# A change to a kernel

A Trainium2 kernel in raw Bass. Each change is traced through the code before it is run; then its result is given, and at the end why.

## The inputs

The reference program's inputs, by name, type and shape:

~~~text
r_user_dense: float32 [2048, 25]
r_user_id: int32 [2048]
r_item_id: int32 [2048]
r_item_category: int32 [2048]
r_item_dur_bkt: int32 [2048]
r_item_dense: float32 [2048, 3]
r_history_seq: int32 [2048, 200]
L0_rec_user_W: float32 [25000, 64]
L0_rec_item_W: float32 [62500, 64]
L0_rec_cat_W: float32 [1000, 16]
L0_rec_dur_W: float32 [20, 8]
L0_rec_hist_W: float32 [62501, 64]
L0_rec_aW0: float32 [256, 64]
L0_rec_ab0: float32 [64]
L0_rec_aW1: float32 [64, 32]
L0_rec_ab1: float32 [32]
L0_rec_aW2: float32 [32, 1]
L0_rec_ab2: float32 [1]
L0_rec_mW0: float32 [244, 256]
L0_rec_mb0: float32 [256]
L0_rec_mW1: float32 [256, 128]
L0_rec_mb1: float32 [128]
L0_rec_mW2: float32 [128, 1]
L0_rec_mb2: float32 [1]
~~~

## The kernel

This version passes the check below. Parts that the changes do not touch are left out, as marked.

~~~python
from contextlib import ExitStack
import concourse.bass as bass
from concourse import mybir
F32 = mybir.dt.float32
I32 = mybir.dt.int32
ALU = mybir.AluOpType
ACT = mybir.ActivationFunctionType
AX = mybir.AxisListType
P = 128
SLOTS = 8
PAIRS = SLOTS // 2
MASKED = -1.0e9
ABSENT = -3.0e9
MIN_CHUNKS = 2
PAD_KEY = 0.25
def build(nc, a, out):
    B, L = a["history"].shape
    LAST = a["hist_W"].shape[0] - 1
    D = a["hist_W"].shape[1]
    G = B // P
    MAXC = L // SLOTS
    T = G * MAXC + 2
    LAST_KEY = -(LAST + 1.0)
    DUMMY = 4
    NK = (G * MAXC + MAXC) * SLOTS
    NU, NI = a["user_W"].shape[0], a["item_W"].shape[0]
    NC_, DC = a["cat_W"].shape
    ND, DD = a["dur_W"].shape
    H1, H2 = a["aW1"].shape
    FU, FI = a["user_dense"].shape[1], a["item_dense"].shape[1]
    M0, M1 = a["mW1"].shape
    X_USER, X_ITEM, X_UD = 0, D, 2 * D
    M_CAT, M_UD = 2 * D, 2 * D + DC + DD
    X_ID = X_UD + FU
    X_POOL = X_ID + FI
    XW = X_POOL + D
    XB = XW - P
    NV = -(-NC_ // P)
    KC = NC_ // NV
    CD = 32
    BF16 = mybir.dt.bfloat16
    N = PAIRS * P
    AW = D + 1
# ... lines 44 to 46 left out
    with ctx:
        def sb(name, shape, dt=F32):
            return ctx.enter_context(nc.sbuf_tensor(name, shape, dt))
        def psum(name, shape):
            return ctx.enter_context(nc.psum_tensor(name, shape, F32))
        def sem(name):
            return ctx.enter_context(nc.semaphore(name))
# ... lines 54 to 67 left out
        gathers_to = sb("gathers_to", [1, T], I32)
# ... lines 69 to 78 left out
        picked = sb("picked", [P, 4, G, G])
        dense_nat = sb("dense_nat", [P, G, FU + FI])
        dense_pick = sb("dense_pick", [P, FU + FI, G])
        probs_pick = sb("probs_pick", [P, G, G])
        probs_nat = sb("probs_nat", [P, G])
        wrap_ids = sb("wrap_ids", [P, 4, G])
        scratch = sb("scratch", [P, G * L])
        in_range = scratch[:, :].rearrange("p (g l) -> p g l", g=G)
        wide = scratch[:, 0:4 * N].rearrange("p (r k n) -> p r k n", r=2, k=2)
        row_count = sb("row_count", [P, G])
        max_col = sb("max_col", [G, 1])
        chunks_i = sb("chunks_i", [G, 1], I32)
        chunks_i2 = sb("chunks_i2", [G, 1], I32)
        chunks_f = sb("chunks_f", [G, 1])
        plan = sb("plan", [1, 64], I32)
        ident = sb("ident", [P, P])
        scan = sb("scan", [G, 2 * G + 1])
        key = sb("key", [P, L])
# ... lines 97 to 125 left out
        x_pe = sb("x_pe", [P, XW])
        xT = sb("xT", [P, 2 * P])
# ... lines 128 to 148 left out
        hl2 = sb("hl2", [H2, 2, N])
        vocab = sb("vocab", [P, NV + 1])
        tab = sb("tab", [P, NV + 1, CD])
        tab_parts = sb("tab_parts", [P, NV + 1, 3 * CD], BF16)
        tab_part = sb("tab_part", [P, NV + 1, CD])
        tab_rest = sb("tab_rest", [P, NV + 1, CD])
        hot = sb("hot", [P, NV + 1, N], BF16)
        cd_T = sb("cd_T", [3 * CD, (G + 1) * P])
        mw_cd = sb("mw_cd", [3 * CD, M0])
        mw0 = sb("mw0", [P, 2, M0])
        mw1 = sb("mw1", [P, 2, M1])
        mw2 = sb("mw2", [P, 1])
        mb0 = sb("mb0", [P, 2])
        mb1 = sb("mb1", [P, 1])
        mb2 = sb("mb2", [P, 1])
        psT = psum("psT", [P, 512])
        psL1 = psum("psL1", [P, 512])
        psL2 = psum("psL2", [P, 512])
        psS = psum("psS", [P, 512])
        psX = psum("psX", [P, 512])
        psM0 = psum("psM0", [P, 512])
# ... lines 170 to 173 left out
        slots_ready = sem("slots_ready")
# ... lines 175 to 178 left out
        hist0_gathered = sem("hist0_gathered")
# ... lines 180 to 184 left out
        pool_zeroed = sem("pool_zeroed")
# ... lines 186 to 198 left out
        last_l3 = sem("last_l3")
        tables_loaded = sem("tables_loaded")
        mlp_loaded = sem("mlp_loaded")
        ids_wide = sem("ids_wide")
        wide_kept = sem("wide_kept")
        hot_ready = sem("hot_ready")
        cd_summed = sem("cd_summed")
        cd_kept = sem("cd_kept")
        dense_step = sem("dense_step")
        plan_ready = sem("plan_ready")
        w_ready = sem("w_ready")
        sorted_ = sem("sorted_")
        sorting = sem("sorting")
        sort_chain = sem("sort_chain")
        prep_step = sem("prep_step")
# ... lines 214 to 234 left out
        xT_done = sem("xT_done")
        xT_ready = sem("xT_ready")
# ... lines 237 to 244 left out
        def grouped(ap):
            return ap.rearrange("(p g) f -> p g f", g=G)
        def load_chunks(eng, g):
            return eng.value_load(plan[0:1, bass.ds(g, 1)], min_val=MIN_CHUNKS, max_val=MAXC)
        def load_before(eng, g):
            return eng.value_load(plan[0:1, bass.ds(g + 32, 1)], min_val=0, max_val=G * MAXC)
        turned = (psT, psX, psM0, psM1)
        last_ps = (psL1, psY)
        block = ctx.enter_context(nc.Block())
        N_CONST, N_WEIGHT, N_DENSE, N_TABLE, N_MLP = 4, 22, 2, 3, 12
        @block.sync
        def _(sp):
            for k in range(4):
                part = slice(k * (G // 4), (k + 1) * (G // 4))
                sp.dma_start(hist_nat[:, part, :], grouped(a["history"])[:, part, :]).then_inc(hist_loaded[k], 16)
            sp.dma_start(lanes[:, :], a["lanes"]).then_inc(consts_loaded, 16)
            sp.dma_start(ident[:, :], a["ident"]).then_inc(consts_loaded, 16)
            sp.dma_start(scan[:, :], a["scan"]).then_inc(consts_loaded, 16)
            sp.dma_start(starts[:, :], a["starts"]).then_inc(consts_loaded, 16)
            sp.dma_start(vocab[:, :], a["vocab"]).then_inc(tables_loaded, 16)
            sp.dma_start(dense_nat[:, :, 0:FU], grouped(a["user_dense"])).then_inc(dense_loaded, 16)
            sp.dma_start(dense_nat[:, :, FU:FU + FI], grouped(a["item_dense"])).then_inc(dense_loaded, 16)
            sp.wait_ge(slots_ready, 2)
            total = sp.value_load(plan[0:1, 32 + G:33 + G], min_val=G * MIN_CHUNKS, max_val=G * MAXC)
            halves = sp.snap((total + 1) // 2)
            for p in range(2):
                sp.wait_ge(sorted_, p + 1)
                sp.dma_start(idx[p][:, :], rows_all[:, p * SLOTS:(p + 1) * SLOTS]).then_inc(idx_loaded[p], 16)
            with sp.Fori(0, halves) as i:
                for p in range(2):
                    count = sp.value_load(gathers_to[0:1, bass.ds(i * 2 + p, 1)], min_val=1, max_val=T * SLOTS)
                    sp.wait_ge(gathered[p], count * 16)
                    sp.sem_inc(landed, 1)
                    sp.wait_ge(sorted_, i * 2 + (3 + p))
                    sp.dma_start(idx[p][:, :], rows_all[:, bass.ds(i * (2 * SLOTS) + (2 + p) * SLOTS, SLOTS)]
                                 ).then_inc(idx_loaded[p], 16)
            sp.sem_inc(landed, 1)
            last = sp.snap(halves * 16 + 16)
            for p in range(2):
                sp.wait_ge(idx_loaded[p], last)
            sp.wait_ge(probs_ready, 2)
            sp.dma_start(out.rearrange("(p g) -> p g", g=G), probs_nat[:, :]).then_inc(stored, 16)
            sp.wait_ge(stored, 16)
        @block.gpsimd
        def _(pool):
            def rows(table, ids, dst):
                return pool.indirect_dma_start(
                    out=dst, out_offset=None, in_=table, in_offset=bass.IndirectOffsetOnAxis(ap=ids, axis=0))
            def slot_row(p, j):
                rows(a["hist_W"], idx[p][:, j:j + 1], hist_in[:, p, j, :]).then_inc(gathered[p], 16)
            pool.memset(vals_all[:, :], LAST_KEY)
            pool.memset(rows_x[:, :, :, :], 1.0)
            pool.memset(hist_in[:, :, :, :], 0.0)
            pool.memset(hist_ids[:, G, :], LAST).then_inc(pool_zeroed, 1)
            pool.wait_ge(pool_zeroed, 1)
            pool.wait_ge(ranks_ready, 1)
            EARLY = 4
            def history(g):
                rows(a["history"], hist_row[:, g:g + 1], hist_ids[:, g, :]
                     ).then_inc(hist_gathered if g else hist0_gathered, 16)
            for g in range(EARLY):
                history(g)
            pool.wait_ge(ids_ready, 1)
            for g in range(G):
                rows(a["item_W"], row_ids[:, 1, g:g + 1], x_all[:, g + 1, X_ITEM:X_ITEM + D]).then_inc(emb_gathered, 16)
            for g in range(EARLY, G):
                history(g)
            for g in range(G):
                rows(a["user_W"], row_ids[:, 0, g:g + 1], x_all[:, g + 1, X_USER:X_USER + D]).then_inc(side_gathered, 16)
            pool.wait_ge(plan_ready, 1)
            pool.wait_ge(zeroed, 1)
            pool.wait_ge(slots_ready, 2)
            total = pool.value_load(plan[0:1, 32 + G:33 + G], min_val=G * MIN_CHUNKS, max_val=G * MAXC)
            with pool.Fori(0, pool.snap((total + 1) // 2)) as i:
# ... lines 319 to 332 left out
        def _(act):
# ... lines 334 to 339 left out
            def load(dst, src):
                act.dma_start(dst, src).then_inc(weights_loaded, 16)
                return 1
# ... lines 343 to 360 left out
            act.dma_start(tab[0:KC, 0:NV, 0:DC], a["cat_W"].rearrange("(k p) f -> p k f", p=KC)
                          ).then_inc(tables_loaded, 16)
            act.dma_start(tab[0:ND, NV, DC:DC + DD], a["dur_W"]).then_inc(tables_loaded, 16)
            mlp_loads = [(mw_cd[k * CD:k * CD + DC + DD, :], a["mW0"][M_CAT:M_UD, :]) for k in range(3)]
            mlp_loads += [(mw0[:, 0, :], a["mW0"][0:P, :]), (mw0[0:XB, 1, :], a["mW0"][M_UD:M_UD + XB, :])]
# ... lines 366 to 372 left out
            assert len(mlp_loads) == N_MLP
            act.sem_inc(copied, 4)
            act.wait_ge(weights_loaded, 16 * n)
            act.wait_ge(setup_pe, 3)
            act.activation(bias_last[:, :], psM0[0:D, 0:1], ACT.Identity, bias=b0[0:D, :]).then_inc(bias_read, 1)
            def keep_wide(r):
                act.wait_ge(ids_wide, r + 1)
                if r >= 2:
                    act.wait_ge(hot_ready, r - 1)
                act.activation(wide[:, r % 2, 0, :], psL1[:, :], ACT.Copy)
                act.activation(wide[:, r % 2, 1, :], psL2[:, :], ACT.Copy).then_inc(wide_kept, 1)
            def keep_cd(r):
                act.wait_ge(cd_summed, r + 1)
                act.activation(cd_T[:, P + r * N:P + (r + 1) * N], psM0[0:3 * CD, :], ACT.Copy).then_inc(cd_kept, 1)
            keep_wide(0)
            keep_wide(1)
            keep_cd(0)
            for r in range(G // 4):
                act.wait_ge(item_turned, r + 1)
                act.activation(itemT[0:D, r * N:(r + 1) * N], turned[r][0:D, :], ACT.Copy).then_inc(item_kept, 1)
            for k in range(G // 4 + 1):
                if k < G // 4:
                    act.wait_ge(last_l1, k + 1)
# ... lines 396 to 399 left out
                if k >= 1:
                    act.wait_ge(last_l2, k)
                    if k >= 3:
                        act.wait_ge(last_l3, k - 2)
                    act.activation(hl2[:, (k - 1) % 2, :], psL2[0:H2, :], ACT.Relu, bias=b1[0:H2, :]
                                   ).then_inc(last_h2, 1)
            keep_cd(1)
            keep_wide(2)
            keep_wide(3)
            keep_cd(2)
            keep_cd(3)
            act.wait_ge(mlp_loaded, 16 * N_MLP)
            def mlp_parts(slot, g1):
                def rows():
                    act.wait_ge(x_ready, g1)
                    act.wait_ge(dense_step, slot * 2 + 1)
                    act.activation(x_pe[:, :], x_all[:, slot, :] if isinstance(slot, int)
                                   else x_all[:, bass.ds(slot, 1), :].rearrange("p o f -> p (o f)"),
                                   ACT.Copy).then_inc(x_copied, 1)
                def transposed_rows():
                    act.wait_ge(xT_done, g1)
                    act.activation(xT[:, 0:P], psX[:, 0:P], ACT.Copy)
                    act.activation(xT[0:XB, P:2 * P], psX[0:XB, P:2 * P], ACT.Copy).then_inc(xT_ready, 1)
                def layer0():
                    act.wait_ge(m0_done, g1)
                    act.activation(m0[:, 0:P], psM0[:, 0:P], ACT.Relu, bias=mb0[:, 0:1])
                    act.activation(m0[:, P:2 * P], psM0[:, P:2 * P], ACT.Relu, bias=mb0[:, 1:2]
                                   ).then_inc(m0_ready, 1)
                def layer1():
                    act.wait_ge(m1_done, g1)
                    act.activation(m1[:, :], psM1[:, 0:P], ACT.Relu, bias=mb1[:, :]).then_inc(m1_ready, 1)
                def logit():
                    act.wait_ge(y_done, g1)
                    dst = logits[:, slot:slot + 1] if isinstance(slot, int) else logits[:, bass.ds(slot, 1)]
                    act.activation(dst, psY[:, 0:1], ACT.Copy).then_inc(y_read, 1)
                return rows, transposed_rows, layer0, layer1, logit
            none = [lambda: None] * 5
            act.sem_inc(weighted, 1)
            act.wait_ge(side_gathered, 16 * G)
            act.wait_ge(pool_zeroed, 1)
            def rows_of(half):
                if isinstance(half, int):
                    return hist_in[:, half, :, :], rows_x[:, half, 0:SLOTS, 0:D]
                return (hist_in[:, bass.ds(half, 1), :, :].rearrange("p o j d -> p (o j) d"),
                        rows_x[:, bass.ds(half, 1), 0:SLOTS, 0:D].rearrange("p o j d -> p (o j) d"))
            def copy_hist(half):
                act.activation(hist_pe[:, :].rearrange("p (j d) -> p j d", d=D), rows_of(half)[0], ACT.Copy
                               ).then_inc(copied, 1)
            def copy_rows(half):
                src, dst = rows_of(half)
                act.activation(dst, src, ACT.Copy).then_inc(copied, 1)
            act.wait_ge(landed, 1)
            copy_hist(0)
            copy_rows(0)
            act.wait_ge(transposed, 1)
            act.activation(hT[:, :], psT[:, :], ACT.Copy).then_inc(hT_ready, 1)
            def chunk(t, mlp=none):
                rows, transposed_rows, layer0, layer1, logit = mlp
# ... lines 458 to 462 left out
                act.wait_ge(l1_done, t + 1)
                act.activation(h1[:, :], psL1[:, :], ACT.Relu, bias=b0[:, :]).then_inc(h1_ready, 1)
                act.wait_ge(pooled, t + 2)
                copy_rows(other)
                transposed_rows()
                act.wait_ge(transposed, t + 2)
                act.activation(hT[:, :], psT[:, :], ACT.Copy).then_inc(hT_ready, 1)
                act.wait_ge(l2_done, t + 1)
                act.activation(h2[:, :], psL2[:, 0:N // 2], ACT.Relu, bias=b1[:, :]).then_inc(h2_ready, 1)
                layer0()
                layer1()
# ... lines 474 to 490 left out
        def _(pe):
            pe.wait_ge(consts_loaded, 16 * N_CONST)
            pe.wait_ge(counts_ready, 1)
            pe.transpose(psX[0:G, 0:P], rank_count[:, :], ident[:, :]).then_inc(setup_pe, 1)
            pe.wait_ge(chunks_ready, 1)
            pe.matmul(psX[0:1, P:P + 2 * G + 1], chunks_f[:, :], scan[:, :], start=True, stop=True
                      )
            pe.matmul(psX[0:G, 2 * P:2 * P + 1], scan[:, G:2 * G], chunks_f[:, :], start=True, stop=True
                      ).then_inc(setup_pe, 1)
            pe.wait_ge(slots_ready, 1)
            pe.matmul(psM1[0:1, 0:T], ones[:, :], in_group[:, :], start=True, stop=True).then_inc(slots_summed, 1)
            pe.wait_ge(w_ready, 1)
            pe.matmul(psM0[0:D, 0:1], w_hist[0:D, 0:D], last_col[:, :], start=True, stop=True
                      ).then_inc(setup_pe, 1)
            def widen(r):
                if r:
                    pe.wait_ge(wide_kept, r)
                for q in range(4):
                    g = 4 * r + q
                    pe.matmul(psL1[:, q * P:(q + 1) * P], rank_rows[:, 2, g:g + 1].broadcast_to([P, P]), ident[:, :],
                              start=True, stop=True)
                    ins = pe.matmul(psL2[:, q * P:(q + 1) * P], rank_rows[:, 3, g:g + 1].broadcast_to([P, P]),
                                    ident[:, :], start=True, stop=True)
                ins.then_inc(ids_wide, 1)
            def look_up(r):
                pe.wait_ge(hot_ready, r + 1)
                if r:
                    pe.wait_ge(cd_kept, r)
                for k in range(NV + 1):
                    rows = KC if k < NV else ND
                    ins = pe.matmul(psM0[0:3 * CD, :], tab_parts[0:rows, k, :], hot[0:rows, k, :],
                                    start=(k == 0), stop=(k == NV))
                ins.then_inc(cd_summed, 1)
            pe.wait_ge(ids_ready, 1)
            widen(0)
            widen(1)
            look_up(0)
            pe.wait_ge(cd_kept, 1)
            pe.wait_ge(emb_gathered, 16 * G)
            pe.wait_ge(bias_read, 1)
            pe.wait_ge(slots_ready, 2)
            for r in range(G // 4):
                for q in range(4):
                    ins = pe.transpose(turned[r][0:D, q * P:(q + 1) * P], x_all[:, 4 * r + q + 1, X_ITEM:X_ITEM + D],
                                       ident[:, :])
                ins.then_inc(item_turned, 1)
            pe.wait_ge(wide_kept, 2)
            for k in range(G // 4 + 2):
                if k < G // 4:
# ... lines 540 to 542 left out
                    pe.matmul(last_ps[k % 2][0:D, :], w_last[:, :], itemT[0:D, k * N:(k + 1) * N],
                              start=True, stop=True).then_inc(last_l1, 1)
                if 0 <= k - 1 < G // 4:
                    pe.wait_ge(last_h1, k)
                    if k >= 2:
                        pe.wait_ge(last_h2, k - 1)
                    pe.matmul(psL2[0:H2, :], w1[0:D, 0:H2], hl1[:, (k - 1) % 2, :], start=True, stop=True
                              ).then_inc(last_l2, 1)
                if k >= 2:
                    pe.wait_ge(last_h2, k - 1)
                    for q in range(4):
                        b = 16 + 4 * (k - 2) + q
                        ins = pe.matmul(psS[:, b:b + 1], hl2[:, (k - 2) % 2, q * P:(q + 1) * P], w2[0:H2, 0:1],
                                        start=True, stop=True)
                    ins.then_inc(last_l3, 1)
            pe.wait_ge(item_low, G // 4)
            look_up(1)
            widen(2)
            widen(3)
            look_up(2)
            look_up(3)
            pe.wait_ge(mlp_loaded, 16 * N_MLP)
            pe.wait_ge(cd_kept, G // 4)
            def transpose_rows():
                for q in range(PAIRS):
                    ins = pe.transpose(psT[:, q * P:(q + 1) * P], hist_pe[:, q * P:(q + 1) * P], ident[:, :])
                ins.then_inc(transposed, 1)
            def mlp_parts(slot, g1):
                def rows():
                    pe.wait_ge(x_copied, g1)
                    pe.transpose(psX[:, 0:P], x_pe[:, 0:P], ident[:, :])
                    pe.transpose(psX[0:XB, P:2 * P], x_pe[:, P:XW], ident[:, :]).then_inc(xT_done, 1)
                def layer0():
                    pe.wait_ge(xT_ready, g1)
                    for h in range(2):
                        pe.matmul(psM0[:, h * P:(h + 1) * P], mw0[:, 0, h * P:(h + 1) * P], xT[:, 0:P],
                                  start=True, stop=False)
                        pe.matmul(psM0[:, h * P:(h + 1) * P], mw0[0:XB, 1, h * P:(h + 1) * P],
                                  xT[0:XB, P:2 * P], start=False, stop=False)
                        ins = pe.matmul(psM0[:, h * P:(h + 1) * P], mw_cd[:, h * P:(h + 1) * P],
                                        cd_T[:, bass.ds(slot * P, P)], start=False, stop=True)
                    ins.then_inc(m0_done, 1)
                def layer1():
                    pe.wait_ge(m0_ready, g1)
                    for h in range(2):
                        ins = pe.matmul(psM1[:, 0:P], mw1[:, h, :], m0[:, h * P:(h + 1) * P],
                                        start=(h == 0), stop=(h == 1))
                    ins.then_inc(m1_done, 1)
                def logit():
                    pe.wait_ge(m1_ready, g1)
                    pe.matmul(psY[:, 0:1], m1[:, :], mw2[:, :], start=True, stop=True).then_inc(y_done, 1)
                return rows, layer0, layer1, logit
            none = [lambda: None] * 4
            def chunk(t, item, mlp=none):
# ... lines 597 to 601 left out
                pe.wait_ge(pT_ready, t + 1)
                pe.matmul(psL1[:, :], w_prod[:, :], pT[:, :], start=False, stop=True).then_inc(l1_done, 1)
                rows()
                pe.wait_ge(copied, t * 2 + 7)
                transpose_rows()
                pe.wait_ge(h1_ready, t + 1)
                for u in range(2):
                    ins = pe.matmul(psL2[u * 2 * H2:(u + 1) * 2 * H2, 0:2 * P], w1[:, :],
                                    h1[:, u * 2 * P:(u + 1) * 2 * P], start=True, stop=True)
                ins.then_inc(l2_done, 1)
                layer0()
                pe.wait_ge(h2_ready, t + 1)
                pe.wait_ge(scores_read, t + 1)
                for q in range(2):
                    dst = psS[:, 0:SLOTS].rearrange("p (u q e) -> p u q e", u=2, q=2)[:, :, q, :]
                    ins = pe.matmul(dst, h2[:, q * P:(q + 1) * P],
                                    w2[:, :].rearrange("p (u e) -> p u e", u=2), start=True, stop=True)
                ins.then_inc(scored, 1)
                layer1()
                logit()
# ... lines 622 to 635 left out
        def _(dve):
            step = [0]
            def chain(ins):
                step[0] += 1
                ins.then_inc(setup_dve, 1)
                dve.wait_ge(setup_dve, step[0])
            dve.memset(x_all[:, 0, :], 0.0)
            dve.memset(e9[:, :], 1.0)
            dve.memset(ones[:, :], 1.0)
            dve.memset(neg_max[:, :], 0.0)
            for w in (w_hist, w_diff, w_prod, w1, w2, mw_cd):
                dve.memset(w[:, :], 0.0)
            dve.memset(cd_T[:, 0:P], 0.0)
            dve.memset(tab[:, :, :], 0.0)
            dve.memset(last_row[:, D:AW], 1.0)
            dve.memset(logits[:, :], 0.0)
            dve.memset(plan[:, :], DUMMY)
            dve.memset(last_score[:, G:G + 1], 0.0).then_inc(zeroed, 1)
            dve.wait_ge(zeroed, 1)
            for k in range(4):
                part = slice(k * (G // 4), (k + 1) * (G // 4))
                dve.wait_ge(hist_loaded[k], 16)
                chain(dve.tensor_scalar(in_range[:, part, :], hist_nat[:, part, :], float(LAST), None, ALU.is_lt))
                ins = dve.tensor_reduce(row_count[:, part], in_range[:, part, :], AX.X, ALU.add)
            chain(ins)
            dve.wait_ge(consts_loaded, 16 * N_CONST)
# ... lines 662 to 699 left out
            chain(dve.tensor_copy(plan[:, 0:G], psX[0:1, P:P + G]))
            dve.tensor_copy(plan[:, 32:33 + G], psX[0:1, P + G:P + 2 * G + 1]).then_inc(plan_ready, 1)
            dve.wait_ge(plan_ready, 1)
            chain(dve.tensor_scalar(before_slots[:, :], psX[0:G, 2 * P:2 * P + 1], float(SLOTS), None, ALU.mult))
# ... lines 704 to 706 left out
            chain(dve.tensor_scalar(in_group[:, :], in_group[:, :], 0.0, float(SLOTS), ALU.max, ALU.min))
            dve.tensor_tensor(in_group[:, :], in_group[:, :], in_later[:, :], ALU.add).then_inc(slots_ready, 1)
            dve.wait_ge(slots_summed, 1)
            chain(dve.tensor_scalar(slots_of[:, :], psM1[0:1, 0:T], 1.0, None, ALU.max))
            dve.sem_inc(slots_ready, 1)
            PREP = 8
            def prepare(g, n0):
                ids = hist_ids[:, bass.ds(g, 1), :].rearrange("p o l -> p (o l)")
                dve.wait_ge(prep_step, n0)
                dve.tensor_scalar(key_wrap[:, :], ids, 0.0, float(LAST + 1), ALU.is_lt, ALU.mult
                                  ).then_inc(prep_step, 1)
                dve.wait_ge(prep_step, n0 + 1)
                dve.tensor_tensor(key_row[:, :], ids, key_wrap[:, :], ALU.add).then_inc(prep_step, 1)
                dve.wait_ge(prep_step, n0 + 2)
                dve.tensor_scalar(key_wrap[:, :], key_row[:, :], 0.0, float(LAST), ALU.max, ALU.min
                                  ).then_inc(prep_step, 1)
                dve.wait_ge(prep_step, n0 + 3)
                dve.tensor_scalar(key_row[:, :], key_wrap[:, :], -1.0, -1.0, ALU.mult, ALU.add
                                  ).then_inc(prep_step, 1)
                dve.tensor_scalar(pen_pad[:, :], ids, 0.0, PAD_KEY, ALU.is_equal, ALU.mult
                                  ).then_inc(prep_step, 1)
                dve.wait_ge(prep_step, n0 + 5)
                dve.tensor_tensor(key[:, :], key_row[:, :], pen_pad[:, :], ALU.add).then_inc(prep_step, 1)
                dve.wait_ge(prep_step, n0 + 6)
                dve.tensor_scalar(key_row[:, :], key[:, :], LAST_KEY, None, ALU.is_le).then_inc(prep_step, 1)
                dve.wait_ge(prep_step, n0 + 7)
                dve.tensor_reduce(n_last[:, bass.ds(g, 1)], key_row[:, :], AX.X, ALU.add).then_inc(prep_step, 1)
            def sort_step(k):
                flat = bass.ds(k * SLOTS, SLOTS)
                dve.max(top8[:, :], key[:, :]).then_inc(sort_chain, 1)
                dve.wait_ge(sort_chain, k * 3 + 1)
                dve.tensor_scalar(rows_all[:, flat], top8[:, :], -1.0, -1.0, ALU.mult, ALU.add
                                  ).then_inc(sorted_, 1)
                dve.tensor_scalar(vals_all[:, flat], top8[:, :], 1.0, None, ALU.mult).then_inc(sort_chain, 1)
                dve.match_replace(key[:, :], top8[:, :], key[:, :], LAST_KEY).then_inc(sort_chain, 1)
                dve.wait_ge(sort_chain, k * 3 + 3)
                dve.sem_inc(sorting, 1)
# ... lines 744 to 756 left out
            START = 4
            def start_score(g, n0):
                n = n_last[:, bass.ds(g, 1)]
                dve.tensor_scalar(has_last[:, :], n, 0.0, None, ALU.is_gt).then_inc(prep_step, 1)
                dve.wait_ge(prep_step, n0 + 1)
                dve.tensor_scalar(has_pen[:, :], has_last[:, :], -ABSENT, ABSENT, ALU.mult, ALU.add
                                  ).then_inc(prep_step, 1)
                dve.tensor_tensor(last_kept[:, :], last_score[:, bass.ds(g, 1)], has_last[:, :], ALU.mult
                                  ).then_inc(prep_step, 1)
                dve.wait_ge(prep_step, n0 + 3)
                dve.tensor_tensor(last_start[:, bass.ds(g, 1)], last_kept[:, :], has_pen[:, :], ALU.add
                                  ).then_inc(prep_step, 1)
            dve.wait_ge(weights_loaded, 16 * (N_WEIGHT + 4))
            dve.tensor_tensor(w_hist[:, :], w_hist[:, :], w_diff[:, :], ALU.add)
            dve.tensor_scalar(w_item[D:P, :], w_item[D:P, :], -1.0, None, ALU.mult)
            chain(dve.tensor_tensor(w_tmp[:, :], w_item[0:D, 0:D], w_diff_lo[:, :], ALU.subtract))
            dve.scalar_tensor_tensor(out=w_last[:, :], in0=w_prod[0:D, 0:D], scalar=last_col[:, :],
                                     in1=w_tmp[:, :], op0=ALU.mult, op1=ALU.add).then_inc(w_ready, 1)
            chain(dve.tensor_copy(sums[0][:, :], slots_of[:, :]))
            shift, k = 2, 0
            while shift < T:
                dve.tensor_copy(sums[1 - k][:, 0:shift], sums[k][:, 0:shift])
                chain(dve.tensor_tensor(sums[1 - k][:, shift:T], sums[k][:, shift:T], sums[k][:, 0:T - shift],
                                        ALU.add))
                shift, k = 2 * shift, 1 - k
            dve.tensor_copy(gathers_to[:, :], sums[k][:, :]).then_inc(slots_ready, 1)
            dve.wait_ge(tables_loaded, 16 * N_TABLE)
            rest = tab
            for k in range(3):
                part = tab_parts[:, :, k * CD:(k + 1) * CD]
                chain(dve.tensor_copy(part, rest[:, :, :]))
                if k < 2:
                    chain(dve.tensor_copy(tab_part[:, :, :], part))
                    chain(dve.tensor_tensor(tab_rest[:, :, :], rest[:, :, :], tab_part[:, :, :], ALU.subtract))
                    rest = tab_rest
            def find_ids(r):
                dve.wait_ge(wide_kept, r + 1)
                if r:
                    dve.wait_ge(cd_summed, r)
                for k in range(NV + 1):
                    ins = dve.tensor_scalar(hot[:, k, :], wide[:, r % 2, k // NV, :], vocab[:, k:k + 1], None,
                                            ALU.is_equal)
                ins.then_inc(hot_ready, 1)
            find_ids(0)
            for r in range(G // 4):
                dve.wait_ge(item_kept, r + 1)
                dve.tensor_copy(itemT[D:P, r * N:(r + 1) * N], turned[r][0:D, :]).then_inc(item_low, 1)
            find_ids(1)
            PER_GROUP = PREP + 4 + START
            dve.sem_inc(prep_step, 1)
            FIRST = 1
            dve.wait_ge(pool_zeroed, 1)
            dve.wait_ge(hist0_gathered, 16)
            with dve.Fori(0, 1) as z:
                n_first, k_first = load_chunks(dve, z), load_before(dve, z)
                prepare(z, z + FIRST)
                dve.wait_ge(prep_step, z + (FIRST + PREP))
                dve.sem_inc(sorting, 1)
                with dve.Fori(0, n_first) as c:
                    sort_step(k_first + c)
            dve.wait_ge(last_l3, G // 4)
            chain(dve.tensor_scalar(last_score[:, 0:G], psS[:, 16:16 + G], b2[:, :], None, ALU.add))
            find_ids(2)
            find_ids(3)
            dve.wait_ge(dense_loaded, 16 * N_DENSE)
            dve.sem_inc(scores_read, 1)
            dve.sem_inc(pooled, 1)
            dve.sem_inc(dense_step, 1)
            dve.wait_ge(hist_gathered, 16 * (G - 1))
            def times_item(g, t):
                item = itemT[:, bass.ds(g * P, P)].rearrange("p (o n) -> p o n", o=1).broadcast_to([P, PAIRS, P])
                dve.wait_ge(hT_ready, t + 1)
                dve.tensor_tensor(pT[:, :].rearrange("p (q n) -> p q n", q=PAIRS),
                                  psT[:, :].rearrange("p (q n) -> p q n", q=PAIRS), item, ALU.mult
                                  ).then_inc(pT_ready, 1)
            def sum_before(t, half, other):
                dve.wait_ge(weighted, t + 1)
                dve.wait_ge(copied, t * 2 + 4)
                dve.wait_ge(pooled, t + 1)
                dve.tensor_tensor(prod[:, :, :],
                                  rows_x[:, bass.ds(other, 1), :, :].rearrange("p o j f -> p (o j) f"),
                                  e9[:, :].rearrange("p (j o) -> p j o", o=1).broadcast_to([P, SLOTS + 1, AW]),
                                  ALU.mult).then_inc(soft_step, 1)
                dve.wait_ge(soft_step, t * 3 + 1)
                dve.tensor_reduce(rows_x[:, bass.ds(half, 1), SLOTS, :].rearrange("p o f -> p (o f)"),
                                  prod[:, :, :].rearrange("p j f -> p f j"), AX.X, ALU.add).then_inc(pooled, 1)
            def softmax(t):
                flat = bass.ds(t * SLOTS, SLOTS)
                dve.wait_ge(scored, t + 1)
                dve.scalar_tensor_tensor(out=score9[:, 0:SLOTS], in0=psS[:, 0:SLOTS], scalar=b2[:, :],
                                         in1=keep_all[:, flat], op0=ALU.add, op1=ALU.mult
                                         ).then_inc(scores_read, 1)
                dve.wait_ge(scores_read, t + 2)
                dve.tensor_tensor(score9[:, 0:SLOTS], score9[:, 0:SLOTS], pen_all[:, flat], ALU.add
                                  ).then_inc(soft_step, 1)
                dve.wait_ge(soft_step, t * 3 + 3)
                dve.tensor_reduce(neg_max[:, :], score9[:, :], AX.X, ALU.max, negate=True).then_inc(masked, 1)
            def go_on(g, t, half, other):
                times_item(g, t)
                sum_before(t, half, other)
                dve.tensor_scalar(score9[:, SLOTS:SLOTS + 1], neg_max[:, :], -1.0, None, ALU.mult
                                  ).then_inc(soft_step, 1)
            def pick_dense(g):
                dve.wait_ge(dense_step, g * 2 + 1)
                dve.tensor_tensor(dense_pick[:, :, :], dense_nat[:, :, :].rearrange("p g f -> p f g"),
                                  is_at[:, bass.ds(g, 1), :].broadcast_to([P, FU + FI, G]), ALU.mult
                                  ).then_inc(dense_step, 1)
                dve.wait_ge(dense_step, g * 2 + 2)
                dve.tensor_reduce(x_all[:, bass.ds(g + 1, 1), X_UD:X_POOL].rearrange("p o f -> p (o f)"),
                                  dense_pick[:, :, :], AX.X, ALU.add).then_inc(dense_step, 1)
            def finish(slot, half, t, n0):
                acc = rows_x[:, bass.ds(half, 1), SLOTS, :].rearrange("p o f -> p (o f)")
                dve.wait_ge(pooled, t + 2)
                dve.reciprocal(inv_sum[:, :], acc[:, D:AW]).then_inc(fin_step, 1)
                dve.wait_ge(fin_step, n0 + 1)
                dst = x_all[:, slot, X_POOL:XW] if isinstance(slot, int) else \
                    x_all[:, bass.ds(slot, 1), X_POOL:XW].rearrange("p o f -> p (o f)")
                dve.tensor_scalar(dst, acc[:, 0:D], inv_sum[:, :], None, ALU.mult).then_inc(x_ready, 1)
                return acc
            with dve.Fori(0, G) as g:
                before = load_before(dve, g)
                steps = g * PER_GROUP + (FIRST + PREP)
                times_item(g, before)
                start = dve.compute_val(dve.snap(before % 2))
# ... lines 881 to 884 left out
                dve.wait_ge(x_ready, g + 1)
                dve.tensor_scalar(acc, last_row[:, :], n_last[:, bass.ds(g, 1)], None, ALU.mult).then_inc(fin_step, 1)
                dve.wait_ge(prep_step, steps + 8)
                dve.tensor_scalar(score9[:, SLOTS:SLOTS + 1], last_start[:, bass.ds(g, 1)], 1.0, None, ALU.mult
# ... lines 889 to 894 left out
                pick_dense(g)
                prepare(g + 1, steps + 8)
                next_before = dve.value_load(plan[0:1, bass.ds(g + 33, 1)], min_val=0, max_val=G * MAXC)
                dve.wait_ge(prep_step, steps + 8 + PREP)
                dve.sem_inc(sorting, 1)
                sort_step(next_before + 0)
                softmax(t)
                sort_step(next_before + 1)
                chunks = load_chunks(dve, g)
                next_chunks = dve.value_load(plan[0:1, bass.ds(g + 1, 1)], min_val=MIN_CHUNKS, max_val=MAXC)
                with dve.Fori(2, chunks) as c:
                    t = dve.snap(before + c)
                    half = dve.compute_val(dve.snap(t % 2))
                    go_on(g, t, half, dve.compute_val(dve.snap((t + 1) % 2)))
                    with dve.If(c < next_chunks):
                        sort_step(next_before + c)
                    softmax(t)
                with dve.If(chunks < next_chunks):
                    with dve.Fori(chunks, next_chunks) as c:
                        sort_step(next_before + c)
            with dve.Fori(0, 1) as z:
                total = dve.value_load(plan[0:1, bass.ds(z + (32 + G), 1)], min_val=G * MIN_CHUNKS, max_val=G * MAXC)
# ... lines 917 to 924 left out
_NAMES = {
# ... lines 926 to 931 left out
def kernel(**inputs):
# ... lines 933 to 941 left out
    lanes = np.tile(np.arange(groups + 1, dtype=np.float32), (P, 1))
# ... lines 943 to 945 left out
    rows = arrays["cat_W"].shape[0] // pieces
    vocab = np.arange(P, dtype=np.float32)[:, None] + np.float32(rows) * np.arange(pieces + 1, dtype=np.float32)
# ... lines 948 to 950 left out
    arrays["starts"] = np.tile(np.arange(t, dtype=np.float32) * SLOTS, (groups, 1))
    args = {k: nc.dram_tensor(f"in_{k}", v.shape, mybir.dt.from_np(v.dtype), kind="ExternalInput").ap()
            for k, v in arrays.items()}
    out = nc.dram_tensor("out_y", [arrays["history"].shape[0]], F32, kind="ExternalOutput").ap()
# ... lines 955 to 958 left out
~~~

## The check

Each version is built for the chip and then run in the instruction-level simulator with its race detector on. The run must end, and the outputs must be finite and agree with the reference within bounds. A version can fail by a data race, a semaphore race, a deadlock, NaN or inf, wrong values, a read of memory that it has not written, or a refusal by the build. The simulator fills memory that was never written with NaN and refuses most reads of bytes that still belong to an earlier tile.

## Change 1, to the kernel above

~~~diff
--- before.py
+++ after.py
@@ -82,9 +82,9 @@
         probs_pick = sb("probs_pick", [P, G, G])
         probs_nat = sb("probs_nat", [P, G])
         wrap_ids = sb("wrap_ids", [P, 4, G])
-        scratch = sb("scratch", [P, G * L])
-        in_range = scratch[:, :].rearrange("p (g l) -> p g l", g=G)
-        wide = scratch[:, 0:4 * N].rearrange("p (r k n) -> p r k n", r=2, k=2)
+        scratch = sb("scratch", [P, max(G * L, 2 * G * P)])
+        in_range = scratch[:, 0:G * L].rearrange("p (g l) -> p g l", g=G)
+        wide = scratch[:, 0:2 * G * P].rearrange("p (k b) -> p k b", k=2)
         row_count = sb("row_count", [P, G])
         max_col = sb("max_col", [G, 1])
         chunks_i = sb("chunks_i", [G, 1], I32)
@@ -152,8 +152,8 @@
         tab_parts = sb("tab_parts", [P, NV + 1, 3 * CD], BF16)
         tab_part = sb("tab_part", [P, NV + 1, CD])
         tab_rest = sb("tab_rest", [P, NV + 1, CD])
-        hot = sb("hot", [P, NV + 1, N], BF16)
-        cd_T = sb("cd_T", [3 * CD, (G + 1) * P])
+        hot = sb("hot", [P, NV + 1, P], BF16)
+        cd_T = sb("cd_T", [3 * CD, P])
         mw_cd = sb("mw_cd", [3 * CD, M0])
         mw0 = sb("mw0", [P, 2, M0])
         mw1 = sb("mw1", [P, 2, M1])
@@ -202,8 +202,6 @@
         ids_wide = sem("ids_wide")
         wide_kept = sem("wide_kept")
         hot_ready = sem("hot_ready")
-        cd_summed = sem("cd_summed")
-        cd_kept = sem("cd_kept")
         dense_step = sem("dense_step")
         plan_ready = sem("plan_ready")
         w_ready = sem("w_ready")
@@ -377,16 +375,10 @@
             act.activation(bias_last[:, :], psM0[0:D, 0:1], ACT.Identity, bias=b0[0:D, :]).then_inc(bias_read, 1)
             def keep_wide(r):
                 act.wait_ge(ids_wide, r + 1)
-                if r >= 2:
-                    act.wait_ge(hot_ready, r - 1)
-                act.activation(wide[:, r % 2, 0, :], psL1[:, :], ACT.Copy)
-                act.activation(wide[:, r % 2, 1, :], psL2[:, :], ACT.Copy).then_inc(wide_kept, 1)
-            def keep_cd(r):
-                act.wait_ge(cd_summed, r + 1)
-                act.activation(cd_T[:, P + r * N:P + (r + 1) * N], psM0[0:3 * CD, :], ACT.Copy).then_inc(cd_kept, 1)
+                act.activation(wide[:, 0, r * N:(r + 1) * N], psL1[:, :], ACT.Copy)
+                act.activation(wide[:, 1, r * N:(r + 1) * N], psL2[:, :], ACT.Copy).then_inc(wide_kept, 1)
             keep_wide(0)
             keep_wide(1)
-            keep_cd(0)
             for r in range(G // 4):
                 act.wait_ge(item_turned, r + 1)
                 act.activation(itemT[0:D, r * N:(r + 1) * N], turned[r][0:D, :], ACT.Copy).then_inc(item_kept, 1)
@@ -403,11 +395,8 @@
                         act.wait_ge(last_l3, k - 2)
                     act.activation(hl2[:, (k - 1) % 2, :], psL2[0:H2, :], ACT.Relu, bias=b1[0:H2, :]
                                    ).then_inc(last_h2, 1)
-            keep_cd(1)
             keep_wide(2)
             keep_wide(3)
-            keep_cd(2)
-            keep_cd(3)
             act.wait_ge(mlp_loaded, 16 * N_MLP)
             def mlp_parts(slot, g1):
                 def rows():
@@ -419,7 +408,8 @@
                 def transposed_rows():
                     act.wait_ge(xT_done, g1)
                     act.activation(xT[:, 0:P], psX[:, 0:P], ACT.Copy)
-                    act.activation(xT[0:XB, P:2 * P], psX[0:XB, P:2 * P], ACT.Copy).then_inc(xT_ready, 1)
+                    act.activation(xT[0:XB, P:2 * P], psX[0:XB, P:2 * P], ACT.Copy)
+                    act.activation(cd_T[:, :], psX[0:3 * CD, 2 * P:3 * P], ACT.Copy).then_inc(xT_ready, 1)
                 def layer0():
                     act.wait_ge(m0_done, g1)
                     act.activation(m0[:, 0:P], psM0[:, 0:P], ACT.Relu, bias=mb0[:, 0:1])
@@ -512,20 +502,9 @@
                     ins = pe.matmul(psL2[:, q * P:(q + 1) * P], rank_rows[:, 3, g:g + 1].broadcast_to([P, P]),
                                     ident[:, :], start=True, stop=True)
                 ins.then_inc(ids_wide, 1)
-            def look_up(r):
-                pe.wait_ge(hot_ready, r + 1)
-                if r:
-                    pe.wait_ge(cd_kept, r)
-                for k in range(NV + 1):
-                    rows = KC if k < NV else ND
-                    ins = pe.matmul(psM0[0:3 * CD, :], tab_parts[0:rows, k, :], hot[0:rows, k, :],
-                                    start=(k == 0), stop=(k == NV))
-                ins.then_inc(cd_summed, 1)
             pe.wait_ge(ids_ready, 1)
             widen(0)
             widen(1)
-            look_up(0)
-            pe.wait_ge(cd_kept, 1)
             pe.wait_ge(emb_gathered, 16 * G)
             pe.wait_ge(bias_read, 1)
             pe.wait_ge(slots_ready, 2)
@@ -556,13 +535,10 @@
                                         start=True, stop=True)
                     ins.then_inc(last_l3, 1)
             pe.wait_ge(item_low, G // 4)
-            look_up(1)
             widen(2)
             widen(3)
-            look_up(2)
-            look_up(3)
             pe.wait_ge(mlp_loaded, 16 * N_MLP)
-            pe.wait_ge(cd_kept, G // 4)
+            pe.wait_ge(wide_kept, G // 4)
             def transpose_rows():
                 for q in range(PAIRS):
                     ins = pe.transpose(psT[:, q * P:(q + 1) * P], hist_pe[:, q * P:(q + 1) * P], ident[:, :])
@@ -571,7 +547,13 @@
                 def rows():
                     pe.wait_ge(x_copied, g1)
                     pe.transpose(psX[:, 0:P], x_pe[:, 0:P], ident[:, :])
-                    pe.transpose(psX[0:XB, P:2 * P], x_pe[:, P:XW], ident[:, :]).then_inc(xT_done, 1)
+                    pe.transpose(psX[0:XB, P:2 * P], x_pe[:, P:XW], ident[:, :])
+                    pe.wait_ge(hot_ready, slot + 1)
+                    for k in range(NV + 1):
+                        rows = KC if k < NV else ND
+                        ins = pe.matmul(psX[0:3 * CD, 2 * P:3 * P], tab_parts[0:rows, k, :], hot[0:rows, k, :],
+                                        start=(k == 0), stop=(k == NV))
+                    ins.then_inc(xT_done, 1)
                 def layer0():
                     pe.wait_ge(xT_ready, g1)
                     for h in range(2):
@@ -580,7 +562,7 @@
                         pe.matmul(psM0[:, h * P:(h + 1) * P], mw0[0:XB, 1, h * P:(h + 1) * P],
                                   xT[0:XB, P:2 * P], start=False, stop=False)
                         ins = pe.matmul(psM0[:, h * P:(h + 1) * P], mw_cd[:, h * P:(h + 1) * P],
-                                        cd_T[:, bass.ds(slot * P, P)], start=False, stop=True)
+                                        cd_T[:, :], start=False, stop=True)
                     ins.then_inc(m0_done, 1)
                 def layer1():
                     pe.wait_ge(m0_ready, g1)
@@ -645,7 +627,7 @@
             dve.memset(neg_max[:, :], 0.0)
             for w in (w_hist, w_diff, w_prod, w1, w2, mw_cd):
                 dve.memset(w[:, :], 0.0)
-            dve.memset(cd_T[:, 0:P], 0.0)
+            dve.memset(hot[:, :, :], 0.0).then_inc(hot_ready, 1)
             dve.memset(tab[:, :, :], 0.0)
             dve.memset(last_row[:, D:AW], 1.0)
             dve.memset(logits[:, :], 0.0)
@@ -772,6 +754,18 @@
             chain(dve.tensor_tensor(w_tmp[:, :], w_item[0:D, 0:D], w_diff_lo[:, :], ALU.subtract))
             dve.scalar_tensor_tensor(out=w_last[:, :], in0=w_prod[0:D, 0:D], scalar=last_col[:, :],
                                      in1=w_tmp[:, :], op0=ALU.mult, op1=ALU.add).then_inc(w_ready, 1)
+            PER_GROUP = PREP + 4 + START
+            dve.sem_inc(prep_step, 1)
+            FIRST = 1
+            dve.wait_ge(pool_zeroed, 1)
+            dve.wait_ge(hist0_gathered, 16)
+            with dve.Fori(0, 1) as z:
+                n_first, k_first = load_chunks(dve, z), load_before(dve, z)
+                prepare(z, z + FIRST)
+                dve.wait_ge(prep_step, z + (FIRST + PREP))
+                dve.sem_inc(sorting, 1)
+                with dve.Fori(0, n_first) as c:
+                    sort_step(k_first + c)
             chain(dve.tensor_copy(sums[0][:, :], slots_of[:, :]))
             shift, k = 2, 0
             while shift < T:
@@ -789,36 +783,13 @@
                     chain(dve.tensor_copy(tab_part[:, :, :], part))
                     chain(dve.tensor_tensor(tab_rest[:, :, :], rest[:, :, :], tab_part[:, :, :], ALU.subtract))
                     rest = tab_rest
-            def find_ids(r):
-                dve.wait_ge(wide_kept, r + 1)
-                if r:
-                    dve.wait_ge(cd_summed, r)
-                for k in range(NV + 1):
-                    ins = dve.tensor_scalar(hot[:, k, :], wide[:, r % 2, k // NV, :], vocab[:, k:k + 1], None,
-                                            ALU.is_equal)
-                ins.then_inc(hot_ready, 1)
-            find_ids(0)
             for r in range(G // 4):
                 dve.wait_ge(item_kept, r + 1)
                 dve.tensor_copy(itemT[D:P, r * N:(r + 1) * N], turned[r][0:D, :]).then_inc(item_low, 1)
-            find_ids(1)
-            PER_GROUP = PREP + 4 + START
-            dve.sem_inc(prep_step, 1)
-            FIRST = 1
-            dve.wait_ge(pool_zeroed, 1)
-            dve.wait_ge(hist0_gathered, 16)
-            with dve.Fori(0, 1) as z:
-                n_first, k_first = load_chunks(dve, z), load_before(dve, z)
-                prepare(z, z + FIRST)
-                dve.wait_ge(prep_step, z + (FIRST + PREP))
-                dve.sem_inc(sorting, 1)
-                with dve.Fori(0, n_first) as c:
-                    sort_step(k_first + c)
             dve.wait_ge(last_l3, G // 4)
             chain(dve.tensor_scalar(last_score[:, 0:G], psS[:, 16:16 + G], b2[:, :], None, ALU.add))
-            find_ids(2)
-            find_ids(3)
             dve.wait_ge(dense_loaded, 16 * N_DENSE)
+            dve.wait_ge(wide_kept, G // 4)
             dve.sem_inc(scores_read, 1)
             dve.sem_inc(pooled, 1)
             dve.sem_inc(dense_step, 1)
@@ -864,6 +835,12 @@
                 dve.wait_ge(dense_step, g * 2 + 2)
                 dve.tensor_reduce(x_all[:, bass.ds(g + 1, 1), X_UD:X_POOL].rearrange("p o f -> p (o f)"),
                                   dense_pick[:, :, :], AX.X, ALU.add).then_inc(dense_step, 1)
+            def find_ids(g):
+                dve.wait_ge(xT_done, g + 1)
+                for k in range(NV + 1):
+                    ins = dve.tensor_scalar(hot[:, k, :], wide[:, k // NV, bass.ds(g * P, P)], vocab[:, k:k + 1],
+                                            None, ALU.is_equal)
+                ins.then_inc(hot_ready, 1)
             def finish(slot, half, t, n0):
                 acc = rows_x[:, bass.ds(half, 1), SLOTS, :].rearrange("p o f -> p (o f)")
                 dve.wait_ge(pooled, t + 2)
@@ -900,6 +877,7 @@
                 sort_step(next_before + 0)
                 softmax(t)
                 sort_step(next_before + 1)
+                find_ids(g)
                 chunks = load_chunks(dve, g)
                 next_chunks = dve.value_load(plan[0:1, bass.ds(g + 1, 1)], min_val=MIN_CHUNKS, max_val=MAXC)
                 with dve.Fori(2, chunks) as c:
~~~

### Trace

1. Hunks in the diff's order.
 - `scratch` becomes max(G*L, 2*G*P) wide; `wide` becomes [P, 2, G*P], still aliasing `in_range`.
 - `hot` shrinks from N to P columns; `cd_T` shrinks from (G+1)*P to P columns.
 - Semaphores `cd_summed` and `cd_kept` go.
 - ACT: `keep_wide` writes a full-width slice per round; `keep_cd` and its calls go; `transposed_rows` also copies `psX[0:3 * CD, 2 * P:3 * P]` to `cd_T`.
 - PE: `look_up` and the `cd_kept` waits go; a `wide_kept` wait of G//4 is added; `rows` waits on `hot_ready` and runs the lookup into psX; `layer0` reads `cd_T[:, :]`.
 - DVE: a memset of `hot` increments `hot_ready`; the block from `PER_GROUP` to the first group's sort moves above the `sums` scan that makes `gathers_to`; the old `find_ids` goes; a `wide_kept` wait is added; a per-group `find_ids(g)` waits on `xT_done`.

2. Shapes and space. `keep_wide(0)` to `keep_wide(3)` with N = 512 give G = 16, so `wide` needs 2*16*128 = 4096 floats, 16 KiB. `cd_T` loses 16*128*4 = 8 KiB, and `hot` loses 384*2 bytes per row block. The old `wide` needed at least 2048 floats of `scratch`, so the growth is at most 8 KiB, which the loss in `cd_T` covers. Column r*N + q*P equals (4r+q)*P = g*P, so `wide[:, k // NV, bass.ds(g * P, P)]` takes group g. The operand is SBUF, [P, P], fp32 in and bf16 out, which is legal on VectorE. This closes.

3. Does `wide` overwrite `in_range` while VectorE reads it? ACT writes after `ids_wide`, which follows PE's `pe.wait_ge(ids_ready, 1)`. The printed `in_range` reads end in `chain(ins)` at the start of VectorE's stream. The producer of `ids_ready` is left out, so only the printed part closes.

4. Is `hot` written while PE reads it? The memset brings `hot_ready` to 1. Slot 0 waits for 0+1 = 1, and its last lookup matmul brings `xT_done` to 1. `find_ids(0)` waits for `xT_done` 1, writes `hot`, and brings `hot_ready` to 2. Slot 1 waits for 2. In the middle, slot 7 waits for 8, given by `find_ids(6)`, and ends at `xT_done` 8, which `find_ids(7)` awaits. At the end `find_ids(15)` gives 17 and slot 16 waits for 17. The Trainium skill says MATMULs complete in program order, so the increment on the last one covers the reads. The memset is ordered before later VectorE writes by `dve.wait_ge(zeroed, 1)`. This closes.

5. Can that ring deadlock? Slot g's `rows` needs `x_copied`, which needs `x_ready` g+1 and `dense_step` 2g+1. Both are supplied before `find_ids(g)`: the loop already waits `dve.wait_ge(x_ready, g + 1)`, and `pick_dense(g-1)` left `dense_step` at 2g+1. Which chunk of a group carries the mlp is partly left out. `find_ids(g)` follows two chunks' softmax, so no cycle shows.

6. psX. The lookup fills columns 256 to 383 of one 512-column bank and 96 partitions. Its `start` clears the bank's written bits, but the two transposes before it never accumulate, so their data stays. In `transposed_rows`, ACT reads the bank only after `xT_done`, now on the last lookup matmul. The next slot's transposes come after `layer0`'s `pe.wait_ge(xT_ready, g1)`, and that increment is on ACT's last psX read. `cd_T` has the same pair: written before `xT_ready`, read in `layer0`, and rewritten only after the next `xT_done`. All 96 rows are written.

7. Waits removed with `look_up`. psM0 as `turned[2]` was covered by `cd_kept`; its remaining earlier reader is `bias_last`, covered by `pe.wait_ge(bias_read, 1)`. `widen(2)` reuses psL1 and psL2. PE has by then waited for `last_h1` 4 at k = 4 and `last_h2` 4 at k = 5, so ACT's reads are finished. `wide_kept` then guards `widen(3)`, and the new `wide_kept` wait of 4 protects psL1 in the chunks. These close.

8. The moved block on VectorE. Its inputs are `plan`, written earlier by the same engine under `plan_ready`, `hist_ids[:, 0]` under `hist0_gathered`, and the pool memsets under `pool_zeroed`. `prep_step` still starts from 1 and `sorting` from 1. Nothing it waits on needs `gathers_to` or the tables in the printed lines. No deadlock shows here.

9. What did the sort's former position order? `sorted_` is incremented inside `sort_step`. Formerly `dve.tensor_copy(gathers_to[:, :], sums[k][:, :]).then_inc(slots_ready, 1)` preceded the first sort. Now it follows the whole of group 0's sort, and about log2(T) chained scan rounds stand between.

10. Who reads `gathers_to`? SyncE does: `count = sp.value_load(gathers_to[0:1, bass.ds(i * 2 + p, 1)], ...)`. Before the first trip it waits `sp.wait_ge(slots_ready, 2)` and then `sp.wait_ge(sorted_, p + 1)` for p = 0 and 1.

11. Values of `slots_ready`: the `in_group` add gives 1, `dve.sem_inc(slots_ready, 1)` gives 2, and the `gathers_to` copy gives 3. SyncE waits for 2, which does not include the copy. Formerly `sorted_` 1 came from a VectorE instruction after the copy, with waits between, so it carried the order. Now `sorted_` 2 comes from step k = 1 of the first group, ahead of the copy.

12. First trip by hand, n_first = 2. At k = 1 the `rows_all` instruction brings `sorted_` to 2. SyncE issues the second idx DMA and loads `gathers_to[0]` at once. VectorE still has `vals_all`, `match_replace`, then `sums[0]` and every scan round before it writes `gathers_to`. No semaphore lies between the load and the write in either direction. A larger n_first widens the gap.

13. Does anything else hold SyncE back? `gathered[p]` is waited on only after the load, because it uses `count`. The idx DMA's completion is not awaited before the loop. The left-out pool lines cannot delay SyncE's printed waits beyond `sorted_`. So the read and the write of `gathers_to` are unordered.

14. Consequence. The printed lines show no earlier write of `gathers_to`, so the load would also take never-written bytes, and a bad count could fail its bound or stall SyncE. That form depends on timing; the missing order does not.

15. Weighing. The `hot`, `cd_T` and psX rings close. The sort's move ahead of the `gathers_to` copy drops the only order SyncE relied on, on every schedule. The forecast is a data race on `gathers_to` between SyncE's load and VectorE's copy, with a never-written read as the nearest other form.

Verdict before the run: it fails with a data race (chance of passing: 4 in 100).

### Result

The version read memory that it had not written, or went out of bounds.

~~~text
RuntimeError: Attempt to read data for sbuf tensor gathers_to (id: 21) accessed memory that's uninitialized
~~~

## Trying a fix

Steps 11 to 14 of the trace found this. The uninitialized `gathers_to` (id: 21) is SyncE's load, let through by `slots_ready` 2 and `sorted_` 2. A repair must await `slots_ready` 3; placing it directly before the loop keeps the moved sort and both early `idx` loads.

~~~diff
--- before.py
+++ after.py
@@ -269,4 +269,5 @@
                 sp.wait_ge(sorted_, p + 1)
                 sp.dma_start(idx[p][:, :], rows_all[:, p * SLOTS:(p + 1) * SLOTS]).then_inc(idx_loaded[p], 16)
+            sp.wait_ge(slots_ready, 3)
             with sp.Fori(0, halves) as i:
                 for p in range(2):
~~~

The third `slots_ready` increment sits on the `gathers_to` copy, so every load now follows that write. VectorE reaches the copy after group 0's sort without needing anything SyncE issues inside the loop, so no deadlock appears. The count rises no further, and no space is added. The remaining risk is a second fault in the left-out Pool loop or around `hot` and `wide`; the printed rings close, so a pass is likely. Chance of passing: 87 in 100.

The patched version passed the check.

The run confirms that awaiting the copy before the loop removes the unwritten read; the patched version was not run on a chip. The patch cures the fault. The moved sort stays ahead of the scan, and the two first `idx` loads do not wait for it. The wait gives up nothing that the kernel could keep, since the loop's first instruction loads `gathers_to`. The word "must" above is too strict: moving the `sums` scan and the `gathers_to` copy back above the moved sort would also restore the order. No other printed line reads `gathers_to`, and Pool's left-out loop lines were not examined.

## Why change 1 failed

The Trainium skill's page "Trainium Architecture — The Big Picture" states that the engines run in parallel and synchronize only through semaphores. A wait therefore carries only the work ordered before the increments it counts. Before the change, the copy preceded the first `sort_step` on VectorE, so SyncE's waits on `sorted_` carried it.

A chip, not run, could be harmed too: where the load comes before the copy, `count` would be whatever bytes lay there, so `sp.wait_ge(gathered[p], count * 16)` could pass early or never.

The trace in hindsight. Steps 9 to 13 found the missing order and its buffer, and the passing run of the patched version bears them out. The wrong step is 15, which forecast a data race and put the never-written read second; the verdict followed it. Step 14 had named the read that the message reports.

Step 12 already held the reason for the other ranking: at `sorted_` 2 SyncE "loads `gathers_to[0]` at once" while `vals_all`, `match_replace` and every chained scan round stand before the copy. On such a run the load comes first, on memory that no printed line had written. The check's text lists such a read as a failure of its own, so the printed order was enough to rank it first.

Step 12's claim that a larger n_first widens the gap holds, since those sort steps also precede the copy.

To carry over. When a block is moved ahead of a write on its engine, check whether a semaphore raised in the block was what ordered another engine's read after that write, and recount the reader's other waits. If the read now comes well before the buffer's only write, expect an unwritten read ahead of a race report.
